# Residual-norm GNN kernel: more blocks on the split fp32r path, high-part rounding redistributed between ScalarE and GpSimd, y scratch row merged, sign bias given as a constant

A Trainium2 kernel in raw Bass, reviewed for correctness before it was run.

## The reference

~~~python
import numpy as np
import jax
import jax.numpy as jnp
def _softmax(x, axis=-1):
    return jax.nn.softmax(x, axis=axis)
def _gelu(x):
    return jax.nn.gelu(x, approximate=True)
def _silu(x):
    return jax.nn.silu(x)
def _sigmoid(x):
    return jax.nn.sigmoid(x)
def _layernorm(x, axis=-1, eps=1e-05):
    m = jnp.mean(x, axis=axis, keepdims=True)
    v = jnp.var(x, axis=axis, keepdims=True)
    return (x - m) / jnp.sqrt(v + eps)
def _scatter_add(tgt, idx, src, axis=0):
    return tgt.at[idx].add(src)
def _segment_sum(src, seg, n):
    return jax.ops.segment_sum(src, seg, n)
kernel_name = 'mk_adj_resnorm_d1_adj_r2_c579a3'
def setup_inputs(seed: int=0):
    np.random.seed(seed)
    _w = jnp.asarray
    def _rec_inputs():
        import jax
        import jax.numpy as jnp
        _gk = jax.random.key(seed)
        x = -0.0002928 + 1 * jax.random.normal(jax.random.fold_in(_gk, 1), (4096, 256), jnp.float32)
        _a = jax.random.bernoulli(jax.random.fold_in(_gk, 2), 0.00195312, (4096, 4096))
        _a = jnp.logical_or(_a, jnp.swapaxes(_a, -1, -2))
        _a = jnp.logical_or(_a, jnp.eye(4096, dtype=bool))
        _af = _a.astype(jnp.float32)
        _af = _af * jax.random.uniform(jax.random.fold_in(_gk, 3), (4096, 4096), jnp.float32, 0.05, 5.41998)
        adj = _af
        return (x, adj)
    x, adj = _rec_inputs()
    def _L0_gnn_setup():
        import jax, jax.numpy as jnp
        import numpy as np
        N = 4096
        D = 256
        EPS = 1e-12
        key = jax.random.key(seed)
        k1, k2 = jax.random.split(key)
        cur = jax.random.normal(k1, (N, D), dtype=jnp.float32)
        incidence_m = jax.random.normal(k2, (N, N), dtype=jnp.float32)
        return {'cur': cur, 'incidence_m': incidence_m}
    _L0_gnn_all = _L0_gnn_setup()
    _L0_gnn_in = {k: v for k, v in _L0_gnn_all.items() if k in ()}
    del _L0_gnn_all
    return {'x': x, 'adj': adj}
def reference(x, adj):
    import jax
    import jax.numpy as jnp
    def _L0_gnn_ref(cur, incidence_m):
        import jax, jax.numpy as jnp
        import numpy as np
        N = 4096
        D = 256
        EPS = 1e-12
        mask = incidence_m > 0
        head = jax.lax.stop_gradient(mask.astype(incidence_m.dtype))
        head = head / jnp.maximum(jnp.sqrt(jnp.sum(head * head, axis=-1, keepdims=True)), EPS)
        inc = incidence_m + head
        edge_fea = inc @ cur
        edge_degree = jnp.sum(inc, axis=-1, keepdims=True)
        return edge_fea / edge_degree
    x = _layernorm(x + _L0_gnn_ref(x, adj), axis=-1)
    return x
_drawn_inputs = setup_inputs
def setup_inputs(seed=0):
    import zlib
    import numpy as np
    out = dict(_drawn_inputs(seed))
    spreads = {}
    factors = {}
    for name, (base, spread) in spreads.items():
        noise = np.random.default_rng([zlib.crc32(name.encode()), seed]).standard_normal(out[name].shape)
        drawn = base * np.exp(spread * noise) if base else spread * noise
        out[name] = jnp.asarray(drawn.astype(out[name].dtype))
    for name, factor in factors.items():
        out[name] = (out[name] * factor).astype(out[name].dtype)
    return out
~~~

## The kernel before

This version passed the check below.

~~~python
import concourse.bass as bass
from concourse import mybir
from contextlib import ExitStack
def gnn_resnorm_kernel(nc: bass.Bass, x: bass.AP, adj: bass.AP, out: bass.AP):
    fp32 = mybir.dt.float32
    fp32r = mybir.dt.float32r
    bf16 = mybir.dt.bfloat16
    ALU = mybir.AluOpType
    ACT = mybir.ActivationFunctionType
    P = 128
    N, D = x.shape
    TILES = N // P
    SQ = 32
    G = P // SQ
    COLS = N // G
    B = COLS // SQ
    NATIVE = 6
    SPLIT = B - NATIVE
    EPS = 1e-5
    SIGN_SCALE = 2.0 ** 60
    SIGN_BIAS = -2.0 ** -90
    FOUR_DMAS = 16 * G
    PORT_ORDER = [0, 2, 1, 3]
    adj_v = adj.rearrange("(t q r) (g c) -> t g r q c", q=G, r=SQ, g=G)
    x_v = x.rearrange("(g b j) d -> g j b d", g=G, j=SQ)
    x_rows = x.rearrange("(t p) d -> t p d", p=P)
    out_rows = out.rearrange("(t p) d -> t p d", p=P)
    ctx = ExitStack()
    with ctx:
        def sb(name, shape, dt):
            return ctx.enter_context(nc.sbuf_tensor(name, shape, dt))
        def pb(name, shape, dt):
            return ctx.enter_context(nc.psum_tensor(name, shape, dt))
        def sem(name):
            return ctx.enter_context(nc.semaphore(name))
        raw = sb("raw", [P, 2, G, COLS], fp32)
        inc = sb("inc", [P, G, COLS], fp32)
        incT = sb("incT", [P, 2, B, G, SQ], fp32)
        x_split = sb("x_split", [P, SPLIT, 2, D], fp32r)
        x_native = sb("x_native", [P, NATIVE, D], fp32)
        inc_split0 = sb("inc_split0", [P, 2, SPLIT, G, SQ], fp32r)
        with nc.sbuf_tensor("x_stage", [P, SPLIT, D], fp32) as x_stage:
            pass
        inc_split1 = sb("inc_split1", [P, 2, SPLIT, G, SQ], fp32r)
        inc_split = [inc_split0, inc_split1]
        rows = sb("rows", [P, 7, D], fp32)
        xres = rows[:, 0:2, :]
        y_main = rows[:, 2, :]
        y = rows[:, 3:5, :]
        result = rows[:, 5:7, :]
        sign_out = sb("sign_out", [P, COLS], bf16)
        part_sums = sb("part_sums", [P, 2, 2, G], fp32)
        count = sb("count", [P, 2, G], fp32)
        norm = sb("norm", [P, 2, G], fp32)
        half = sb("half", [P, G], fp32)
        minus_half = sb("minus_half", [P, 1], fp32)
        sign_bias = sb("sign_bias", [P, 1], fp32)
        table_load = sb("table_load", [P, 1], fp32)
        quad_sum = sb("quad_sum", [P, P], fp32)
        own_quarter = sb("own_quarter", [P, G], fp32)
        deg_pick = sb("deg_pick", [P, G], fp32)
        deg = sb("deg", [P, 1], fp32)
        rdeg = sb("rdeg", [P, 1], fp32)
        stats = sb("stats", [P, 6], fp32)
        stats_seen = sb("stats_seen", [P, 1], fp32)
        mean_var = sb("mean_var", [P, 2, 2], fp32)
        var_eps = sb("var_eps", [P, 2], fp32)
        rstd = sb("rstd", [P, 2], fp32)
        scaled = [pb(f"scaled{i}", [P, COLS], fp32) for i in range(2)]
        edge = [pb(f"edge{i}", [P, 512], fp32) for i in range(2)]
        sums = [pb(f"sums{i}", [P, 512], fp32) for i in range(2)]
        first_sums = [sums[0], sums[1], edge[0], edge[1]]
        raw_in = [[sem(f"raw_in{s}{k}") for k in range(G)] for s in range(2)]
        x_in = [sem(f"x_in{i}") for i in range(4)]
        x_native_in = sem("x_native_in")
        x_hi_by_act = sem("x_hi_by_act")
        x_lo_by_pool = sem("x_lo_by_pool")
        x_lo_by_dve = sem("x_lo_by_dve")
        xres_in = [sem(f"xres_in{s}") for s in range(2)]
        consts_ready = sem("consts_ready")
        const_step = sem("const_step")
        signs_ready = sem("signs_ready")
        first_summed = sem("first_summed")
        first_count = sem("first_count")
        first_norm = sem("first_norm")
        summed = sem("summed")
        count_ready = sem("count_ready")
        norm_ready = sem("norm_ready")
        scaled_ready = sem("scaled_ready")
        inc_ready = sem("inc_ready")
        incT_ready = sem("incT_ready")
        hi_by_act = sem("hi_by_act")
        hi_by_pool = sem("hi_by_pool")
        lo_by_pool = sem("lo_by_pool")
        native_done = sem("native_done")
        hi_used = sem("hi_used")
        edge_ready = sem("edge_ready")
        dve_step = sem("dve_step")
        y_ready = sem("y_ready")
        var_ready = sem("var_ready")
        rstd_ready = sem("rstd_ready")
        result_ready = sem("result_ready")
        stored = [sem(f"stored{s}") for s in range(2)]
        block = ctx.enter_context(nc.Block())
        PAIRS = TILES // 2
        FIRST_SPLIT = 2
        X_AT = [0, 7, 14, 20, SPLIT]
        X_LO_POOL = [0, 1]
        X_LO_DVE = [2, 3]
        ACT_HI = [0, 3]
        POOL_HI = [1, 2]
        def x_part(c, h):
            return x_split[:, X_AT[c]:X_AT[c + 1], h, :]
        def x_staged(c):
            return x_stage[:, X_AT[c]:X_AT[c + 1], :]
        def hi_of(s, q):
            return inc_split[s][:, 0, :, q, :]
        def lo_of(s, q):
            return inc_split[s][:, 1, :, q, :]
        def steps_to(t):
            return 5 * t - FIRST_SPLIT if t >= FIRST_SPLIT else 4 * t
        def load_piece(eng, t, s, k, g):
            eng.dma_start(raw[SQ * g:SQ * (g + 1), s, k, :], adj_v[t, g, :, k, :]).then_inc(raw_in[s][k], 16)
        @block.sync
        def _(sp):
            def load_quarter(t, s, k, reuse):
                if reuse:
                    sp.wait_ge(inc_ready, G * t - 2 * G + k + 1)
                for g in PORT_ORDER:
                    load_piece(sp, t, s, k, g)
            def load_residual(t, s, reuse):
                if reuse:
                    sp.wait_ge(y_ready, t - 1)
                sp.dma_start(xres[:, s, :], x_rows[t]).then_inc(xres_in[s], 16)
            def store(t, s):
                sp.wait_ge(result_ready, t + 1)
                sp.dma_start(out_rows[t], result[:, s, :]).then_inc(stored[s], 16)
            for k in range(G):
                for g in (0, 1):
                    load_piece(sp, 0, 0, k, g)
            for g in PORT_ORDER:
                sp.dma_start(x_native[SQ * g:SQ * (g + 1), :, :], x_v[g, :, SPLIT:B, :]).then_inc(x_native_in, 16)
            for k in range(G):
                load_quarter(1, 1, k, False)
            for c in range(4):
                for g in PORT_ORDER:
                    sp.dma_start(x_stage[SQ * g:SQ * (g + 1), X_AT[c]:X_AT[c + 1], :],
                                 x_v[g, :, X_AT[c]:X_AT[c + 1], :]).then_inc(x_in[c], 16)
            for s in range(2):
                load_residual(s, s, False)
            for s in range(2):
                for k in range(G):
                    load_quarter(2 + s, s, k, True)
            with sp.Fori(2, PAIRS) as u:
                for s in range(2):
                    t = 2 * u + s
                    for k in range(G):
                        load_quarter(t, s, k, True)
                    store(t - 4, s)
                    load_residual(t - 2, s, True)
            for s in range(2):
                store(TILES - 4 + s, s)
                load_residual(TILES - 2 + s, s, True)
            for s in range(2):
                store(TILES - 2 + s, s)
            for s in range(2):
                sp.wait_ge(stored[s], 16 * PAIRS)
        @block.scalar
        def _(act):
            def sign_quarter(t, s, u, q, first=False, reuse=True):
                act.wait_ge(raw_in[s][q], (u + 1) * FOUR_DMAS)
                if not first:
                    act.wait_ge(signs_ready, G * t + q)
                if q == 0 and reuse:
                    act.wait_ge(summed, t - 2)
                nc.scalar.activation(sign_out[:, :], raw[:, s, q, :], ACT.Sign, scale=SIGN_SCALE,
                                     bias=sign_bias[:, 0:1], accum_out=part_sums[:, s, 1, q:q + 1]).then_inc(signs_ready, 1)
            def scale_quarter(t, s, q, first=False):
                if first:
                    act.wait_ge(first_norm, q + 1)
                elif q == 0:
                    act.wait_ge(norm_ready, t)
                if not first or q >= 2:
                    act.wait_ge(inc_ready, G * t + q - 1)
                nc.scalar.mul(scaled[q % 2][:, :], raw[:, s, q, :], norm[:, s, q:q + 1]).then_inc(scaled_ready, 1)
            def round_quarter(t, s, q, reuse=True, staged=False):
                if reuse and not staged:
                    act.wait_ge(hi_used, t - 1 - FIRST_SPLIT)
                if staged:
                    act.wait_ge(edge_ready, t - 1)
                    act.wait_ge(x_lo_by_pool, len(X_LO_POOL))
                    act.wait_ge(x_lo_by_dve, len(X_LO_DVE))
                act.wait_ge(incT_ready, G * t + q + 1)
                nc.scalar.copy(hi_of(s, q), incT[:, s, 0:SPLIT, q, :]).then_inc(hi_by_act, 1)
            def split_x_hi(c):
                act.wait_ge(x_in[c], FOUR_DMAS)
                nc.scalar.copy(x_part(c, 0), x_staged(c)).then_inc(x_hi_by_act, 1)
            def tile(t, s, u, signs1=True, signs2=True, reuse=True, staged=False):
                scale_quarter(t, s, 2)
                if signs1:
                    sign_quarter(t + 1, 1 - s, u + s, 2)
                    sign_quarter(t + 1, 1 - s, u + s, 3)
                round_quarter(t, s, 0, reuse, staged)
                scale_quarter(t, s, 3)
                if signs2:
                    sign_quarter(t + 2, s, u + 1, 0)
                if signs1:
                    scale_quarter(t + 1, 1 - s, 0)
                if signs2:
                    sign_quarter(t + 2, s, u + 1, 1)
                if signs1:
                    scale_quarter(t + 1, 1 - s, 1)
                round_quarter(t, s, 3, reuse, staged)
            for k in range(G):
                for g in (2, 3):
                    load_piece(act, 0, 0, k, g)
            act.wait_ge(consts_ready, 1)
            nc.scalar.activation(table_load[:, :], sign_bias[:, :], ACT.Sign)
            sign_quarter(0, 0, 0, 0, first=True, reuse=False)
            sign_quarter(0, 0, 0, 1, reuse=False)
            scale_quarter(0, 0, 0, first=True)
            sign_quarter(0, 0, 0, 2, reuse=False)
            scale_quarter(0, 0, 1, first=True)
            sign_quarter(0, 0, 0, 3, reuse=False)
            scale_quarter(0, 0, 2, first=True)
            scale_quarter(0, 0, 3, first=True)
            for q in range(G):
                sign_quarter(1, 1, 0, q, reuse=False)
            for q in range(G):
                scale_quarter(1, 1, q)
            for c in range(4):
                split_x_hi(c)
            for q in range(G):
                sign_quarter(2, 0, 1, q, reuse=False)
            scale_quarter(2, 0, 0)
            scale_quarter(2, 0, 1)
            sign_quarter(3, 1, 1, 0)
            sign_quarter(3, 1, 1, 1)
            tile(2, 0, 1, reuse=False)
            tile(3, 1, 1, staged=True)
            with act.Fori(2, PAIRS - 1) as u:
                tile(2 * u, 0, u)
                tile(2 * u + 1, 1, u)
            tile(TILES - 2, 0, PAIRS - 1, signs2=False)
            tile(TILES - 1, 1, PAIRS - 1, signs1=False, signs2=False)
        @block.gpsimd
        def _(pool):
            nc.gpsimd.memset(quad_sum[:, :], 0.0).then_inc(const_step, 1)
            nc.gpsimd.memset(half[:, :], 0.5)
            nc.gpsimd.memset(minus_half[:, :], -0.5)
            nc.gpsimd.memset(sign_bias[:, :], SIGN_BIAS)
            nc.gpsimd.memset(own_quarter[:, :], 0.0).then_inc(const_step, 1)
            pool.wait_ge(const_step, 2)
            for g in range(G):
                v = quad_sum[:, :].rearrange("p (g j) -> p g j", g=G)
                nc.gpsimd.affine_select(out=v, in_=v, compare_op=ALU.not_equal, fill=0.5, base=-SQ * g,
                                        pattern=[[0, G], [-1, SQ]], channel_multiplier=1).then_inc(const_step, 1)
                pool.wait_ge(const_step, 3 + g)
            for g in range(G):
                last = nc.gpsimd.memset(own_quarter[SQ * g:SQ * (g + 1), g:g + 1], 2.0)
            last.then_inc(consts_ready, 1)
            def norm_of(t, s):
                pool.wait_ge(count_ready, t)
                nc.gpsimd.tensor_tensor(norm[:, s, :], count[:, s, :], half[:, :], ALU.pow).then_inc(norm_ready, 1)
            def rstd_of(t, s):
                pool.wait_ge(var_ready, t + 1)
                nc.gpsimd.tensor_tensor(rstd[:, s:s + 1], var_eps[:, s:s + 1], minus_half[:, :],
                                        ALU.pow).then_inc(rstd_ready, 1)
            def low_quarter(t, s, q, reuse=False, behind=None):
                if reuse:
                    pool.wait_ge(edge_ready, t - 1)
                if behind is not None:
                    pool.wait_ge(incT_ready, G * t + behind + 1)
                t_split = t - FIRST_SPLIT
                if q in ACT_HI:
                    pool.wait_ge(hi_by_act, len(ACT_HI) * t_split + ACT_HI.index(q) + 1)
                else:
                    pool.wait_ge(hi_by_pool, len(POOL_HI) * t_split + POOL_HI.index(q) + 1)
                nc.gpsimd.tensor_tensor(lo_of(s, q), incT[:, s, 0:SPLIT, q, :], hi_of(s, q).bitcast(fp32),
                                        ALU.subtract).then_inc(lo_by_pool, 1)
            def round_quarter(t, s, q):
                nc.gpsimd.tensor_scalar(hi_of(s, q), incT[:, s, 0:SPLIT, q, :], 1.0, 1.0,
                                        ALU.mult, ALU.mult).then_inc(hi_by_pool, 1)
            def split_x_lo(c):
                pool.wait_ge(x_hi_by_act, c + 1)
                nc.gpsimd.tensor_tensor(x_part(c, 1), x_staged(c), x_part(c, 0).bitcast(fp32),
                                        ALU.subtract).then_inc(x_lo_by_pool, 1)
            def tile(t, s, reuse=True, staged=False, more=True):
                if more:
                    norm_of(t + 1, 1 - s)
                if staged:
                    pool.wait_ge(x_hi_by_act, len(X_AT) - 1)
                    pool.wait_ge(x_lo_by_dve, len(X_LO_DVE))
                low_quarter(t, s, 0, reuse, behind=1)
                round_quarter(t, s, 1)
                rstd_of(t - 2, s)
                low_quarter(t, s, 1, behind=2)
                round_quarter(t, s, 2)
                low_quarter(t, s, 2)
                low_quarter(t, s, 3)
            for q in range(G):
                pool.wait_ge(first_count, q + 1)
                nc.gpsimd.tensor_tensor(norm[:, 0, q:q + 1], count[:, 0, q:q + 1], half[:, 0:1],
                                        ALU.pow).then_inc(first_norm, 1)
            norm_of(1, 1)
            for c in X_LO_POOL:
                split_x_lo(c)
            norm_of(2, 0)
            tile(2, 0, reuse=False)
            tile(3, 1, staged=True)
            with pool.Fori(2, PAIRS - 1) as u:
                tile(2 * u, 0)
                tile(2 * u + 1, 1)
            tile(TILES - 2, 0)
            tile(TILES - 1, 1, more=False)
            for s in range(2):
                rstd_of(TILES - 2 + s, s)
        @block.vector
        def _(dve):
            def split_x_lo(c):
                dve.wait_ge(x_hi_by_act, c + 1)
                nc.vector.tensor_tensor(x_part(c, 1), x_staged(c), x_part(c, 0).bitcast(fp32),
                                        ALU.subtract).then_inc(x_lo_by_dve, 1)
            def first_count_of(q):
                dve.wait_ge(first_summed, q + 1)
                nc.vector.tensor_scalar(count[:, 0, q:q + 1], first_sums[q][:, 0:1], float(N // 2), 1.0,
                                        ALU.add, ALU.max).then_inc(first_count, 1)
            def count_of(t, s):
                dve.wait_ge(summed, t)
                nc.vector.tensor_scalar(count[:, s, :], sums[s][:, G:2 * G], float(N // 2), 1.0,
                                        ALU.add, ALU.max).then_inc(count_ready, 1)
            def inc_quarter(t, s, q, reuse=True, reuse_deg=True):
                if reuse:
                    dve.wait_ge(incT_ready, G * t - G + q + 1)
                if reuse_deg and q == 0:
                    dve.wait_ge(summed, t)
                dve.wait_ge(scaled_ready, G * t + q + 1)
                nc.vector.scalar_tensor_tensor(inc[:, q, :], raw[:, s, q, :], 0.0, scaled[q % 2][:, :],
                                               ALU.is_gt, ALU.add,
                                               accum_out=part_sums[:, s, 0, q:q + 1]).then_inc(inc_ready, 1)
            def transpose_quarter(t, s, q, slot_split=True, reuse_slot=True):
                if q == 0:
                    if slot_split:
                        dve.wait_ge(lo_by_pool, G * (t - FIRST_SPLIT) - G)
                    elif reuse_slot:
                        dve.wait_ge(edge_ready, t - 1)
                    if slot_split:
                        dve.wait_ge(native_done, t - 1 - FIRST_SPLIT)
                dve.wait_ge(inc_ready, G * t + q + 1)
                nc.vector.transpose(incT[:, s, :, q, :],
                                    inc[:, q, :].rearrange("p (b j) -> p b j", j=SQ)).then_inc(incT_ready, 1)
            def residual(t, s, u, native=False):
                def step(ins):
                    ins.then_inc(dve_step, 1)
                def after(k):
                    dve.wait_ge(dve_step, steps_to(t) + k - (1 if native and k > 2 else 0))
                dve.wait_ge(summed, t + 2)
                step(nc.vector.scalar_tensor_tensor(deg_pick[:, :], sums[s][:, 0:G], 1.0, own_quarter[:, :],
                                                    ALU.mult, ALU.mult, accum_out=deg[:, :]))
                yield
                after(1)
                step(nc.vector.reciprocal(rdeg[:, :], deg[:, :]))
                yield
                dve.wait_ge(edge_ready, t + 1)
                dve.wait_ge(xres_in[s], 16 * (u + 1))
                after(2)
                if native:
                    nc.vector.scalar_tensor_tensor(y[:, s, :], edge[s][:, 0:D], rdeg[:, :], xres[:, s, :],
                                                   ALU.mult, ALU.add).then_inc(y_ready, 1)
                else:
                    step(nc.vector.scalar_tensor_tensor(y_main[:, :], edge[s][:, D:2 * D], rdeg[:, :], xres[:, s, :],
                                                        ALU.mult, ALU.add))
                    yield
                    after(3)
                    nc.vector.scalar_tensor_tensor(y[:, s, :], edge[s][:, 0:D], rdeg[:, :], y_main[:, :],
                                                   ALU.mult, ALU.add).then_inc(y_ready, 1)
                yield
                dve.wait_ge(y_ready, t + 1)
                step(nc.vector.bn_stats(stats[:, :], y[:, s, :]))
                yield
                after(4)
                nc.vector.tensor_copy(stats_seen[:, :], stats[:, 0:1])
                step(nc.vector.bn_aggr(mean_var[:, s, :], stats[:, :]))
                yield
                after(5)
                nc.vector.tensor_scalar(var_eps[:, s:s + 1], mean_var[:, s, 1:2], EPS, None,
                                        ALU.add).then_inc(var_ready, 1)
                yield
            def normalise(t, s, u, reuse):
                dve.wait_ge(rstd_ready, t + 1)
                if reuse:
                    dve.wait_ge(stored[s], 16 * u)
                nc.vector.tensor_scalar(result[:, s, :], y[:, s, :], mean_var[:, s, 0:1], rstd[:, s:s + 1],
                                        ALU.subtract, ALU.mult).then_inc(result_ready, 1)
            def tile(t, s, u, native=False, slot_split=True, norm_before=True, reuse_result=True, more=True):
                steps = residual(t - 2, s, u - 1, native)
                inc_quarter(t, s, 0)
                next(steps, None)
                if norm_before:
                    normalise(t - 3, 1 - s, u - 2 + s, reuse_result)
                inc_quarter(t, s, 1)
                next(steps, None)
                transpose_quarter(t, s, 0, slot_split)
                next(steps, None)
                inc_quarter(t, s, 2)
                next(steps, None)
                if more:
                    count_of(t + 1, 1 - s)
                transpose_quarter(t, s, 1, slot_split)
                next(steps, None)
                inc_quarter(t, s, 3)
                next(steps, None)
                transpose_quarter(t, s, 2, slot_split)
                next(steps, None)
                transpose_quarter(t, s, 3, slot_split)
            first_count_of(0)
            first_count_of(1)
            inc_quarter(0, 0, 0, False, False)
            first_count_of(2)
            transpose_quarter(0, 0, 0, False, False)
            inc_quarter(0, 0, 1, False, False)
            first_count_of(3)
            transpose_quarter(0, 0, 1, False, False)
            inc_quarter(0, 0, 2, False, False)
            transpose_quarter(0, 0, 2, False, False)
            inc_quarter(0, 0, 3, False, False)
            transpose_quarter(0, 0, 3, False, False)
            count_of(1, 1)
            for q in range(G):
                inc_quarter(1, 1, q, True, False)
                transpose_quarter(1, 1, q, False, False)
            for c in X_LO_DVE:
                split_x_lo(c)
            count_of(2, 0)
            tile(2, 0, 1, native=True, slot_split=False, norm_before=False)
            tile(3, 1, 1, native=True, slot_split=False, reuse_result=False)
            tile(4, 0, 2, reuse_result=False)
            tile(5, 1, 2)
            with dve.Fori(3, PAIRS - 1) as u:
                tile(2 * u, 0, u)
                tile(2 * u + 1, 1, u)
            tile(TILES - 2, 0, PAIRS - 1)
            tile(TILES - 1, 1, PAIRS - 1, more=False)
            normalise(TILES - 3, 1, PAIRS - 2, True)
            for s in range(2):
                for _ in residual(TILES - 2 + s, s, PAIRS - 1):
                    pass
                normalise(TILES - 2 + s, s, PAIRS - 1, True)
        @block.tensor
        def _(pe):
            def sum_first(q):
                pe.wait_ge(signs_ready, q + 1)
                nc.tensor.matmul(first_sums[q][:, 0:1], quad_sum[:, :], part_sums[:, 0, 1, q:q + 1],
                                 start=True, stop=True).then_inc(first_summed, 1)
            def sum_signs(t, s):
                pe.wait_ge(signs_ready, G * t + G)
                nc.tensor.matmul(sums[s][:, G:2 * G], quad_sum[:, :], part_sums[:, s, 1, :],
                                 start=True, stop=True).then_inc(summed, 1)
            def sum_quadrants(t, s, reuse=True, signs=True, first=False):
                pe.wait_ge(incT_ready, G * t + G)
                if signs:
                    pe.wait_ge(signs_ready, G * t + 3 * G)
                if first:
                    pe.wait_ge(first_count, G)
                else:
                    pe.wait_ge(count_ready, t)
                if reuse:
                    pe.wait_ge(dve_step, steps_to(t - 2) + 1)
                nc.tensor.matmul(sums[s][:, 0:2 * G], quad_sum[:, :],
                                 part_sums[:, s, :, :].rearrange("p k q -> p (k q)"),
                                 start=True, stop=True).then_inc(summed, 1)
            def native_matmul(s, b, x_of_b, start, stop):
                return nc.tensor.matmul(edge[s][:, 0:D], incT[:, s, b, :, :].rearrange("p q j -> p (q j)"), x_of_b,
                                        start=start, stop=stop)
            def native_tile(t, s, middle):
                pe.wait_ge(incT_ready, G * t + G)
                if t == 0:
                    pe.wait_ge(x_native_in, FOUR_DMAS)
                for n in range(NATIVE):
                    if n in middle:
                        middle[n]()
                    native_matmul(s, SPLIT + n, x_native[:, n, :], n == 0, False)
                for b in range(SPLIT):
                    if t == 0 and b in X_AT:
                        pe.wait_ge(x_in[X_AT.index(b)], FOUR_DMAS)
                    if NATIVE + b in middle:
                        middle[NATIVE + b]()
                    last = native_matmul(s, b, x_stage[:, b, :], False, b == SPLIT - 1)
                return last
            def native_products(t, s, signs):
                pe.wait_ge(incT_ready, G * t + G)
                pe.wait_ge(y_ready, t - 1)
                for n in range(NATIVE):
                    last = native_matmul(s, SPLIT + n, x_native[:, n, :], n == 0, False)
                    if n == SUMS_AT:
                        sum_quadrants(t, s, signs=signs)
                last.then_inc(native_done, 1)
            def split_products(t, s, first):
                t_split = t - FIRST_SPLIT
                pe.wait_ge(hi_by_act, len(ACT_HI) * (t_split + 1))
                pe.wait_ge(hi_by_pool, len(POOL_HI) * (t_split + 1))
                if first:
                    pe.wait_ge(x_lo_by_pool, len(X_LO_POOL))
                    pe.wait_ge(x_lo_by_dve, len(X_LO_DVE))
                for b in range(SPLIT):
                    for c0, c1 in ((0, D), (D, 2 * D)) if b == 0 else ((0, 2 * D),):
                        last = nc.tensor.matmul(edge[s][:, c0:c1], inc_split[s][:, 0, b, :, :].rearrange("p q j -> p (q j)"),
                                                x_split[:, b, :, :].rearrange("p h d -> p (h d)")[:, c0:c1],
                                                start=False, stop=False)
                last.then_inc(hi_used, 1)
                pe.wait_ge(lo_by_pool, G * t_split + G)
                for b in range(SPLIT):
                    last = nc.tensor.matmul(edge[s][:, D:2 * D], inc_split[s][:, 1, b, :, :].rearrange("p q j -> p (q j)"),
                                            x_split[:, b, 0, :], start=False, stop=(b == SPLIT - 1))
                last.then_inc(edge_ready, 1)
            SUMS_AT = 3
            def tile(t, s, signs=True, first=False):
                native_products(t, s, signs)
                split_products(t, s, first)
            pe.wait_ge(consts_ready, 1)
            for q in range(G):
                sum_first(q)
            native_tile(0, 0, {3: lambda: sum_signs(1, 1)}).then_inc(edge_ready, 1)
            native_tile(1, 1, {12: lambda: sum_quadrants(0, 0, reuse=False, first=True),
                               26: lambda: sum_quadrants(1, 1, reuse=False)}).then_inc(edge_ready, 1)
            tile(2, 0, first=True)
            tile(3, 1)
            with pe.Fori(2, PAIRS - 1) as u:
                for s in range(2):
                    tile(2 * u + s, s)
            tile(TILES - 2, 0, signs=False)
            tile(TILES - 1, 1, signs=False)
_INS = ["x", "adj"]
def kernel(**inputs):
    import numpy as _np
    import concourse.bacc as _bacc
    from concourse import mybir as _mybir
    from concourse.bass_utils import run_bass_kernel_spmd as _run
    nc = _bacc.Bacc("TRN2", target_bir_lowering=False, num_devices=1)
    arrays, args = {}, []
    for name in _INS:
        a = _np.ascontiguousarray(inputs[name])
        arrays[f"in_{name}_dram"] = a
        args.append(nc.dram_tensor(f"in_{name}_dram", a.shape, _mybir.dt.from_np(a.dtype), kind="ExternalInput").ap())
    shape = inputs["x"].shape
    args.append(nc.dram_tensor("out_0_dram", shape, _mybir.dt.float32, kind="ExternalOutput").ap())
    gnn_resnorm_kernel(nc, *args)
    r = _run(nc, [arrays], core_ids=[0])
    return r.results[0]["out_0_dram"]
~~~

## The change

The change moves two more of the 32 contraction blocks from the native fp32 matmul to the hi/lo fp32r path (`NATIVE = 4`, `SPLIT = 28`). It rebalances the rounding of the high parts, so ScalarE takes quarters 0, 2 and 3 and GpSimd only quarter 1. The `y_main` row is dropped by accumulating the residual in place in `y`, which gives back some SBUF. The Sign activation takes its bias as an immediate, saving the cost of a pointer operand.

~~~diff
--- before.py
+++ after.py
@@ -13,9 +13,9 @@
     SQ = 32
     G = P // SQ
     COLS = N // G
     B = COLS // SQ
-    NATIVE = 6
+    NATIVE = 4
     SPLIT = B - NATIVE
     EPS = 1e-5
     SIGN_SCALE = 2.0 ** 60
     SIGN_BIAS = -2.0 ** -90
@@ -42,13 +42,12 @@
         with nc.sbuf_tensor("x_stage", [P, SPLIT, D], fp32) as x_stage:
             pass
         inc_split1 = sb("inc_split1", [P, 2, SPLIT, G, SQ], fp32r)
         inc_split = [inc_split0, inc_split1]
-        rows = sb("rows", [P, 7, D], fp32)
+        rows = sb("rows", [P, 6, D], fp32)
         xres = rows[:, 0:2, :]
-        y_main = rows[:, 2, :]
-        y = rows[:, 3:5, :]
-        result = rows[:, 5:7, :]
+        y = rows[:, 2:4, :]
+        result = rows[:, 4:6, :]
         sign_out = sb("sign_out", [P, COLS], bf16)
         part_sums = sb("part_sums", [P, 2, 2, G], fp32)
         count = sb("count", [P, 2, G], fp32)
         norm = sb("norm", [P, 2, G], fp32)
@@ -103,13 +102,13 @@
         stored = [sem(f"stored{s}") for s in range(2)]
         block = ctx.enter_context(nc.Block())
         PAIRS = TILES // 2
         FIRST_SPLIT = 2
-        X_AT = [0, 7, 14, 20, SPLIT]
+        X_AT = [0, 7, 14, 21, SPLIT]
         X_LO_POOL = [0, 1]
         X_LO_DVE = [2, 3]
-        ACT_HI = [0, 3]
-        POOL_HI = [1, 2]
+        ACT_HI = [0, 2, 3]
+        POOL_HI = [1]
         def x_part(c, h):
             return x_split[:, X_AT[c]:X_AT[c + 1], h, :]
         def x_staged(c):
             return x_stage[:, X_AT[c]:X_AT[c + 1], :]
@@ -173,9 +172,9 @@
                     act.wait_ge(signs_ready, G * t + q)
                 if q == 0 and reuse:
                     act.wait_ge(summed, t - 2)
                 nc.scalar.activation(sign_out[:, :], raw[:, s, q, :], ACT.Sign, scale=SIGN_SCALE,
-                                     bias=sign_bias[:, 0:1], accum_out=part_sums[:, s, 1, q:q + 1]).then_inc(signs_ready, 1)
+                                     bias=SIGN_BIAS, accum_out=part_sums[:, s, 1, q:q + 1]).then_inc(signs_ready, 1)
             def scale_quarter(t, s, q, first=False):
                 if first:
                     act.wait_ge(first_norm, q + 1)
                 elif q == 0:
@@ -205,8 +204,9 @@
                 if signs2:
                     sign_quarter(t + 2, s, u + 1, 0)
                 if signs1:
                     scale_quarter(t + 1, 1 - s, 0)
+                round_quarter(t, s, 2, reuse, staged)
                 if signs2:
                     sign_quarter(t + 2, s, u + 1, 1)
                 if signs1:
                     scale_quarter(t + 1, 1 - s, 1)
@@ -293,10 +293,9 @@
                     pool.wait_ge(x_lo_by_dve, len(X_LO_DVE))
                 low_quarter(t, s, 0, reuse, behind=1)
                 round_quarter(t, s, 1)
                 rstd_of(t - 2, s)
-                low_quarter(t, s, 1, behind=2)
-                round_quarter(t, s, 2)
+                low_quarter(t, s, 1)
                 low_quarter(t, s, 2)
                 low_quarter(t, s, 3)
             for q in range(G):
                 pool.wait_ge(first_count, q + 1)
@@ -367,13 +366,13 @@
                 if native:
                     nc.vector.scalar_tensor_tensor(y[:, s, :], edge[s][:, 0:D], rdeg[:, :], xres[:, s, :],
                                                    ALU.mult, ALU.add).then_inc(y_ready, 1)
                 else:
-                    step(nc.vector.scalar_tensor_tensor(y_main[:, :], edge[s][:, D:2 * D], rdeg[:, :], xres[:, s, :],
+                    step(nc.vector.scalar_tensor_tensor(y[:, s, :], edge[s][:, D:2 * D], rdeg[:, :], xres[:, s, :],
                                                         ALU.mult, ALU.add))
                     yield
                     after(3)
-                    nc.vector.scalar_tensor_tensor(y[:, s, :], edge[s][:, 0:D], rdeg[:, :], y_main[:, :],
+                    nc.vector.scalar_tensor_tensor(y[:, s, :], edge[s][:, 0:D], rdeg[:, :], y[:, s, :],
                                                    ALU.mult, ALU.add).then_inc(y_ready, 1)
                 yield
                 dve.wait_ge(y_ready, t + 1)
                 step(nc.vector.bn_stats(stats[:, :], y[:, s, :]))
~~~

## The check

The check is the build for the chip, then a run in the instruction-level simulator with its race detector on. The run must end, and the outputs must be finite and agree with the reference within bounds. The ways it can end:

A. it passes
B. a data race: two accesses to the same memory (SBUF, PSUM or DRAM) that nothing orders, a PSUM bank conflict among them
C. a semaphore race: a wait that different increments can meet, or an increment or clear that is not ordered with a wait and can change what the wait sees
D. deadlock or hang: instructions wait on each other for ever, whether the build finds the cycle, the simulator stops, or the run times out
E. NaN or inf turns up in an output or on the way
F. wrong values: finite, but they differ from the reference by more than the check allows
G. a read of memory that was never written or still holds another tile's data, or an access out of bounds
H. the build refuses the kernel: no space, an operand or instruction that the hardware rules do not allow, or a check of the builder such as low-precision accumulation
I. the chip stops the program with an error

## The review, before the run

**Rounding handoff (most changed).** ScalarE's `tile` issues `round_quarter` for 0, then 2, then 3, matching `ACT_HI = [0, 2, 3]`. `hi_by_act` therefore rises by 3 per tile in index order. GpSimd waits for `3*t_split + index + 1`. PE waits for `3*(t_split+1)` on `hi_by_act` and `t_split+1` on `hi_by_pool`. All four counts agree, and each semaphore has one incrementing engine. The call for quarter 2 is unconditional, so the last two tiles also count.

**Dropped `behind=2`.** It protected GpSimd's own rounding of quarter 2, which is gone. `low_quarter(t, s, 0, reuse, behind=1)` still covers quarter 1 of `incT`. `low_quarter(2)` is ordered through `hi_by_act`, since ScalarE waited for `incT_ready >= 4t+3`. Quarter 3 already relied on that chain.

**Reuse of `hi_of(s, 2)`.** PE's earlier reads are covered by `act.wait_ge(hi_used, t - 1 - FIRST_SPLIT)`. GpSimd's earlier read is covered because `transpose_quarter` waits for `lo_by_pool >= 4(t-3)` before `incT_ready` can rise. For tile 3 the alias with `x_stage` is covered by `edge_ready >= 2`, `x_lo_by_pool` and `x_lo_by_dve`. Both aliased tensors are 28672 bytes per partition.

**Deadlock.** The new ScalarE wait needs transpose 2 of tile t. VectorE reaches it after `count_of(t+1)`, `inc_quarter(t, 3)` and residual steps of tile t-2. `count_of(t+1)` needs the signs of tile t+1, issued earlier in the same ScalarE tile. `inc_quarter(t, 3)` needs `scale_quarter(t, s, 3)`, also earlier. The residual needs PE tile t-2, whose roundings are in ScalarE tile t-2. Nothing depends on a later ScalarE instruction, so there is no cycle.

**`NATIVE = 4` against hard-coded positions.** `SUMS_AT = 3` is still inside `range(4)`, so `sum_quadrants` is emitted, now after the last native matmul. `last` still names that native matmul, so `native_done` marks the right completion even though the increment is attached after another matmul has been emitted. In `native_tile`, positions 3, 12 and 26 still fall within 4 + 28. `X_AT = [0, 7, 14, 21, 28]` gives waits at b = 0, 7, 14 and 21.

**In-place `y`.** The first write increments `dve_step`, and `after(3)` orders the second instruction after it. Both use the same access pattern, so elements line up. The old `y[:, s]` is last read by `normalise(t-4)` in the previous VectorE tile. `after(2)` waits on an instruction issued after that read. The step count stays 5 per split tile, so `steps_to` holds. `load_residual` and PE wait on `y_ready`, which comes from the second instruction.

**SBUF, bytes per partition.** `raw` 32768, `inc` 16384, `incT` 32768, `x_split` 57344, `x_native` 4096, two `inc_split` at 28672 each, `rows` 6144, `sign_out` 2048: 208896. Small tensors add about 0.8 to 1.1 KB, giving about 210000. The Trainium skill's "SBUF — State Buffer" page gives about 208 KiB (212992) usable, leaving about 3 KB. PSUM still uses 4 + 2 + 2 = 8 banks.

**Accumulation.** The native start matmul clears the bank's bits. The first split product of each half is still issued separately, so columns 0:256 accumulate and 256:512 overwrite.

**Sign bias.** `bias=SIGN_BIAS` is a Python float. The skill's "ScalarE: Activation LUTs" page allows immediate scale and bias. Zero maps to -2^-90, hence -1; entries of at least 0.05 map to +1; `N // 2` stays correct. What remains open is whether the builder accepts an arbitrary float bias for Sign, since the earlier code used a pointer tile.

**Numerics.** Two more blocks omit only the lo×lo term, as the other 26 did.

Least trusted: the float `bias=SIGN_BIAS` at build, then the SBUF margin.

A 0.80, B 0.04, C 0.01, D 0.02, E 0.005, F 0.02, G 0.01, H 0.09, I 0.005

Forecast: A

## The result

The version passed the check. It also gave the right result on a Trainium2 chip.

## Which parts matter

Each of these was run through the same check:

- the change without its part at lines 17 to 17 (from `NATIVE = 6`) of the kernel before: passed the check
- the change without its part at lines 46 to 50 (from `rows = sb("rows", [P, 7, D], fp32)`) of the kernel before: passed the check
- the change without its part at lines 107 to 177 (from `X_AT = [0, 7, 14, 20, SPLIT]`) of the kernel before: deadlocked ("DeadlockException: Deadlock detected! / simulate(): machine quiescent with 11 timeline(s) still parked — deadlock: /   core 0 I-1007: parked on SemWait { wait: SyncWait { sync_type: semaphore, id: 127, ant_name: Some("scaled_ready"), wait_mode: sem_ge_imm, wait_value: Some(17), wait_reg: None }, receive_overhead_ns: 7 }")

## Why

**The rounding handoff carries the change.** ScalarE's `tile` now rounds quarters 0, 2 and 3, in that order, and GpSimd rounds only quarter 1. So `hi_by_act` rises by 3 per split tile and `hi_by_pool` by 1. The waits take both numbers from the lists `ACT_HI = [0, 2, 3]` and `POOL_HI = [1]`, through `len(...)` and `.index(q)`, so lists and calls must change together.

**The run without lines 107 to 177 shows this.** It restores `ACT_HI = [0, 3]` and `POOL_HI = [1, 2]` but keeps the new calls. The following is counted from the code.
- In GpSimd's `tile(2, 0, reuse=False)`, `round_quarter(t, s, 1)` brings `hi_by_pool` to 1. A few lines later `low_quarter(t, s, 2)` waits for `2*0 + 1 + 1 = 2`. GpSimd would be the only incrementer, and it has no second rounding in this tile.
- `norm_of(4, 0)` opens GpSimd's next call, `tile(3, 1, staged=True)`, so it lies behind that wait and `norm_ready` stays at 3.
- In ScalarE's `tile(3, 1, 1, staged=True)`, `scale_quarter(t + 1, 1 - s, 0)` waits for `norm_ready` 4. Its increment of `scaled_ready` would be the 17th.
- VectorE's `tile(4, 0, 2, ...)` begins with `inc_quarter(4, 0, 0)`, which waits for `scaled_ready` 4·4 + 0 + 1 = 17. That is the wait in the printed message.

The message prints one of 11 parked timelines, so the rest of this chain rests on the code. That part also restores `X_AT` and the pointer bias; both stood in the version before, which passed.

**Position of the new ScalarE rounding.** It waits for `incT_ready` 4t + 3, the transpose of quarter 2. On VectorE that transpose follows `inc_quarter(t, s, 3)`, which needs `scale_quarter(t, s, 3)`. ScalarE issues that scale earlier in the same tile, so this dependency closes no cycle. Placed before that scale, the rounding would wait on work that its own engine had not reached (not run).

**Reuse of `hi_of(s, 2)`.** PE's reads for tile t-2 are covered by `act.wait_ge(hi_used, t - 1 - FIRST_SPLIT)`. GpSimd's are covered because `transpose_quarter` waits for `lo_by_pool` 4(t-3) before raising `incT_ready`. In tile 3 the slot lies over `x_stage`; `staged` is passed to the new call, so its three waits apply. Omitting `staged` would apply a `hi_used` wait of 0 and lose the explicit guards on this call, though quarter 0 passes the same guards earlier on ScalarE (not run).

**In-place `y`.** `after(3)` stands between the two writes. The previous row in that slot is last read by `normalise(t-4)`, in the preceding VectorE tile. `y_ready` still comes from the second write, so PE cannot overwrite `edge[s]` early.

**Block counts.** `SUMS_AT = 3` lies inside `range(4)` by one. With `NATIVE = 3` the call to `sum_quadrants` would vanish from `native_products` (not run). The run with `NATIVE` back at 6 passed, so the other edits work with either block count.

**Space.** The run with `rows` back at seven rows passed, so at least 1024 bytes per partition are spare.

**Not settled.** No run isolates the immediate `bias=SIGN_BIAS` or the in-place `y`; they are shown to work only as part of versions that pass.

## On a chip

A simulator pass alone leaves open whether ScalarE's Sign, with `scale=SIGN_SCALE` and an immediate `bias=SIGN_BIAS`, classifies zeros and positive entries the same way on silicon. The Trainium skill's "ScalarE: Activation LUTs" page allows an immediate bias, applied in one fused multiply-add, but does not describe Sign at such a small argument. Here the reported right result on a Trainium2 chip closes the point for the inputs used, as far as the output shows it.

## The review in hindsight

The forecast of A was right. The deciding step was the first one: "`hi_by_act` therefore rises by 3 per tile in index order", checked against the waits of GpSimd and PE. The run that restored the old lists deadlocked on that bookkeeping, so the review put its first effort in the right place.

The deadlock paragraph was also sound. It placed `scale_quarter(t, s, 3)`, the signs of tile t+1 and the roundings that the residual of tile t-2 needs before the new rounding on ScalarE, and the run ended without a deadlock.

The doubts it kept were the float bias at build and the SBUF margin. The version built, ran and gave the right result on a chip. The run with a seven-row `rows` also passed, which agrees with the estimate of "leaving about 3 KB".

## What to carry to other kernels

When work moves from one engine to another, recount every semaphore that the work increments: per-tile increments on each engine against every wait, including an engine's wait on its own counter. Where the waits are computed from a list, check that the list names exactly the calls each engine makes; here the old lists with the new calls deadlocked. The parked wait in a deadlock message can lie on another engine than the miscount, here two engines away, so follow it back in code order to the increment that never comes.
